# A change to a kernel

A Trainium2 kernel in raw Bass. Each change is traced through the code before it is run; then its result is given, and at the end why.

## The inputs

The reference program's inputs, by name, type and shape:

~~~text
L0_attn_x: float32 [4, 1024, 256]
L0_attn_W_in: float32 [1024, 256]
L0_attn_conv_w: float32 [512, 1, 3]
L0_attn_conv_b: float32 [512]
L0_attn_W_xproj: float32 [96, 512]
L0_attn_W_dt: float32 [512, 64]
L0_attn_b_dt: float32 [512]
L0_attn_A_log: float32 [16]
L0_attn_D: float32 [512]
L0_attn_W_out: float32 [256, 512]
L0_ffn_router_w: float32 [8, 256]
L0_ffn_router_b: float32 [8]
L0_ffn_expert_w: float32 [8, 256, 256]
L0_ffn_expert_b: float32 [8, 256]
L1_attn_wq: float32 [256, 1024]
L1_attn_wk: float32 [256, 1024]
L1_attn_wv: float32 [256, 1024]
L1_attn_wo: float32 [1024, 256]
L1_attn_proj: float32 [64, 64]
L1_attn_w1: float32 [256, 1024]
L1_attn_b1: float32 [1024]
L1_attn_w2: float32 [1024, 256]
L1_attn_b2: float32 [256]
L1_attn_g1: float32 [256]
L1_attn_beta1: float32 [256]
L1_attn_g2: float32 [256]
L1_attn_beta2: float32 [256]
L1_ffn_wqkv: float32 [2, 256, 1536]
L1_ffn_q_scale: float32 [2, 64]
L1_ffn_k_scale: float32 [2, 64]
L1_ffn_wo: float32 [2, 512, 256]
L1_ffn_ln_g: float32 [2, 256]
L1_ffn_ln_b: float32 [2, 256]
L1_ffn_w1: float32 [2, 256, 1364]
L1_ffn_b1: float32 [2, 1364]
L1_ffn_w2: float32 [2, 682, 256]
L1_ffn_b2: float32 [2, 256]
~~~

## The kernel

This version passes the check below. Parts that the changes do not touch are left out, as marked.

~~~python
import concourse.bass as bass
from concourse import mybir
from contextlib import ExitStack
import numpy as np
FP32 = mybir.dt.float32
BF16 = mybir.dt.bfloat16
ALU = mybir.AluOpType
ACT = mybir.ActivationFunctionType
AX = mybir.AxisListType
P = 128
B, L, D = 4, 1024, 256
T = B * L
KD = D // P
BLK = 512
TB = BLK // P
NBLK = T // BLK
NT = T // P
# ... lines 18 to 22 left out
H1, DH = 16, 64
FF1 = 1024
H2 = 8
INNER = H2 * DH
HID2 = int(D * 4 * 2 / 3)
MASKED = -1e30
class Turn:
    def __init__(self, pair, side):
        self.pair, self.side = pair, side
        self.i = pair * 2 + side
    def next(self):
        return Turn(self.pair, 1) if self.side == 0 else Turn(self.pair + 1, 0)
    def before(self):
        return Turn(self.pair, 0) if self.side else Turn(self.pair - 1, 1)
# ... lines 37 to 43 left out
    def __init__(self, sem, per=1, credit=0):
        self.sem, self.per, self.credit = sem, per, credit * per
    def at(self, i, k=None):
        return i * self.per + (self.credit + (self.per if k is None else k))
class Transfers:
    def __init__(self, sems, per=1, credit=0):
        self.sems, self.per, self.credit = sems, 16 * per, 16 * per * credit
    def at(self, turn, back=0):
        return turn.pair * self.per + (self.credit + self.per * (1 - back))
# ... lines 53 to 56 left out
        for sem in (c.sems if isinstance(c, Transfers) else [c.sem]):
# ... lines 58 to 67 left out
    def sb(self, name, shape, dt=FP32):
        return self.ctx.enter_context(self.nc.sbuf_tensor(f"{self.tag}_{name}", shape, dt))
# ... lines 70 to 74 left out
    def counter(self, name, per=1, credit=0):
        return Counter(self.sem(name), per, credit)
    def transfer(self, name, per=1, credit=0):
# ... lines 78 to 82 left out
    def sb(self, name, shape, dt=FP32):
        return self.memory.enter_context(self.nc.sbuf_tensor(f"{self.tag}_{name}", shape, dt))
def tiles_of(rows):
    return rows.rearrange("(t p) d -> p t d", p=P)
def block_rows(stream, turn, shift=0):
# ... lines 88 to 99 left out
def rstd_of(nc, pool, mv, rstd, eps, minus_half, n, mv_ready, eps_added, rstd_ready, i):
    pool.wait_ge(mv_ready.sem, mv_ready.at(i))
    nc.gpsimd.tensor_tensor(rstd[:, 0:n], mv[:, 0:n, 1], eps[:, 0:n], ALU.add).then_inc(eps_added.sem, 1)
    pool.wait_ge(eps_added.sem, eps_added.at(i))
    nc.gpsimd.tensor_tensor(rstd[:, 0:n], rstd[:, 0:n], minus_half[:, 0:n], ALU.pow).then_inc(rstd_ready.sem, 1)
# ... lines 105 to 109 left out
def ahead(eng, body, n=NT):
# ... lines 111 to 115 left out
def trailing(eng, body):
    for i in range(NT):
        body(Turn(i // 2, i % 2), i > 0, i < NT - 1, i < NT - 2)
def state_space_stage(nc, tag, w, src, dst, ident):
# ... lines 120 to 122 left out
    TX = TB + 1
    SLOTS = 3
    with ExitStack() as ctx:
# ... lines 126 to 133 left out
        minus_half, minus_one, eps = s.sb("minus_half", [P, TX]), s.sb("minus_one", [P, TX]), s.sb("eps", [P, TX])
# ... lines 135 to 158 left out
        consts = s.counter("consts")
# ... lines 160 to 162 left out
        sums_ready, mv_ready = s.counter("sums_ready", per=2), s.counter("mv_ready")
        eps_added, rstd_ready = s.counter("eps_added"), s.counter("rstd_ready")
        mean_turned, shift_ready = s.counter("mean_turned"), s.counter("shift_ready")
        h0_ready, res_ready = s.counter("h0_ready", credit=1), s.counter("res_ready", credit=1)
# ... lines 167 to 173 stand in the diff
        xd_made, xd_ready = s.counter("xd_made"), s.counter("xd_ready")
        bc_turned, bcT_ready = s.counter("bc_turned"), s.counter("bcT_ready")
        uT_made, uT_ready = s.counter("uT_made", per=TB), s.counter("uT_ready", per=TB)
# ... lines 177 to 196 left out
        def _(sp):
# ... lines 198 to 221 left out
            def store(k, half):
                sp.wait_ge(out_ready.sem, out_ready.at(k, half + 1))
                first = k * BLK + half * 2 * P
                sp.dma_start(tiles_of(dst[first:first + 2 * P, :]), out[:, half, :, :]).then_inc(out_sent.sems[half], 16)
# ... lines 226 to 235 left out
        def _(pool):
            give_credit(pool, res_ready, sums_odd)
            nc.gpsimd.memset(minus_half[:, :], -0.5)
            nc.gpsimd.memset(minus_one[:, :], -1.0)
            nc.gpsimd.memset(mv[:, :, :], 1.0)
            nc.gpsimd.memset(eps[:, :], EPS).then_inc(consts.sem, 1)
            pool.wait_ge(consts.sem, consts.at(0))
            def norm_factors(k):
                pool.wait_ge(mv_ready.sem, mv_ready.at(k))
                nc.gpsimd.tensor_tensor(rstd[:, :], mv[:, :, 1], eps[:, :], ALU.add).then_inc(eps_added.sem, 1)
                nc.gpsimd.tensor_tensor(shift[:, :], mv[:, :, 0], minus_one[:, :], ALU.mult).then_inc(mean_turned.sem, 1)
                pool.wait_ge(eps_added.sem, eps_added.at(k))
                nc.gpsimd.tensor_tensor(rstd[:, :], rstd[:, :], minus_half[:, :], ALU.pow).then_inc(rstd_ready.sem, 1)
# ... lines 249 to 251 left out
            def residual(k):
                pool.wait_ge(h0_ready.sem, h0_ready.at(k))
                nc.gpsimd.tensor_tensor(x[:, k % SLOTS, :, :], x[:, k % SLOTS, :, :], h0[:, :, :],
                                        ALU.add).then_inc(res_ready.sem, 1)
# ... lines 256 to 268 left out
            def add_odd(i, j):
# ... lines 270 to 274 left out
                nc.gpsimd.tensor_tensor(acc[:, k % 2, t, :], acc[:, k % 2, t, :], weighted[:, j, :], ALU.add)\
# ... lines 276 to 299 left out
        def _(act):
            give_credit(act, weighed)
            def copy_z(k, c):
                act.wait_ge(z_made.sem, z_made.at(k, c + 1))
# ... lines 304 to 311 stand in the diff
            def turn_u(k, t):
                act.wait_ge(uT_made.sem, uT_made.at(k, t + 1))
                nc.scalar.activation(uT[:, k % 2, t, :], pf[(t + 1) % 2][:, :], ACT.Copy).then_inc(uT_ready.sem, 1)
# ... lines 315 to 319 left out
            def hidden(k, d):
                act.wait_ge(tp_ready.sem, tp_ready.at(k, d + 1))
                nc.scalar.activation(hT[:, k % 2, d, 0:BLK], pf[d][:, :], ACT.Copy).then_inc(hT_ready.sem, 1)
            def hidden_after(k):
                act.wait_ge(after_tp.sem, after_tp.at(k // 2))
                nc.scalar.activation(hT[:, 0, :, BLK:BLK + 1], pf[0][:, 0:KD].unsqueeze(2), ACT.Copy).then_inc(after_hT.sem, 1)
            def u_after(k):
                act.wait_ge(after_made.sem, after_made.at(k // 2))
                nc.scalar.activation(u[:, :, BLK + 1:BLK + 2], pf[1][:, 0:CT].unsqueeze(2), ACT.Copy).then_inc(after_copied.sem, 1)
            def projected(k):
                act.wait_ge(xd_made.sem, xd_made.at(k))
                nc.scalar.activation(xd[:, :], pf[0][0:XR, :], ACT.Copy).then_inc(xd_ready.sem, 1)
            def bc_columns(k):
                act.wait_ge(bc_turned.sem, bc_turned.at(k))
                nc.scalar.activation(bcT[:, k % 2, :, :], pf[1][:, 0:TB * R].rearrange("p (t r) -> p t r", r=R),
                                     ACT.Copy).then_inc(bcT_ready.sem, 1)
# ... lines 336 to 376 left out
            def carry_over(i):
                act.wait_ge(state_ready.sem, state_ready.at(i))
                nc.scalar.activation(carry[:, i % NS, :].unsqueeze(2), state[:, i % 2, :, BLK - 1:BLK], ACT.Copy)\
                  .then_inc(carried, 1)
            def weigh(i, j):
# ... lines 382 to 384 left out
                nc.scalar.activation(weighted[:, j, :], pt[1][:, :], ACT.Copy,
# ... lines 386 to 395 left out
                last.then_inc(h0_ready.sem, 1)
            def rest_of_step(i):
                for k in range(N):
# ... lines 399 to 404 stand in the diff
                    elif r == -3:
                        act.wait_ge(abs_ready.sem, abs_ready.at(k))
                        nc.scalar.activation(work[:, :, :], work[:, :, :], ACT.Exp, scale=-1.0).then_inc(soft_steps.sem, 1)
# ... lines 408 to 413 left out
            for i in range(FIRST, END):
                if i == -15:
# ... lines 416 to 419 left out
                    nc.scalar.activation(decay[:, :], decay[:, :], ACT.Copy, scale=-1.0).then_inc(decay_ready.sem, 1)
# ... lines 421 to 440 left out
        def _(dve):
            give_credit(dve, h0_ready, out_ready, state_ready, sums_even, out_sent)
            dve.wait_ge(consts.sem, consts.at(0))
            def statistics(k):
# ... lines 445 to 456 left out
                for t in range(tiles):
                    part = slice(0, 1) if t == TB else slice(0, P)
                    last = nc.vector.bn_aggr(mv[part, t, :], sums[part, t, :])
# ... lines 460 to 467 stand in the diff
                dve.wait_ge(u_copied.sem, u_copied.at(k, c + 1))
                if c == 0:
# ... lines 470 to 475 stand in the diff
                    nc.vector.scalar_tensor_tensor(uc[:, c, :], u[:, c, tap:tap + BLK], conv_w[:, c, tap:tap + 1],
                                                   uc[:, c, :], ALU.mult, ALU.add).then_inc(conv_steps.sem, 1)
            def gate(k, c):
# ... lines 479 to 482 left out
            def output(k, half):
# ... lines 484 to 486 left out
                nc.vector.tensor_tensor(out[:, half, :, :], x[:, k % SLOTS, 2 * half:2 * half + 2, :],
                                        pf[half][:, :].rearrange("p (t d) -> p t d", d=D), ALU.add).then_inc(out_ready.sem, 1)
            def after_second_scan(i):
                for k in range(N):
# ... lines 491 to 497 left out
                    elif r == -1:
                        dve.wait_ge(soft_steps.sem, soft_steps.at(k))
                        dve.wait_ge(relu_ready.sem, relu_ready.at(k))
                        nc.vector.tensor_tensor(dt[:, k % 2, :, :], dt[:, k % 2, :, :], work[:, :, :],
                                                ALU.add).then_inc(dt_ready.sem, 1)
# ... lines 503 to 515 left out
            def scan(i, c):
# ... lines 517 to 527 left out
                nc.vector.tensor_tensor_scan(state[:, i % 2, c, :], da[:, i % 2, c, :], pu[c][:, :],
                                             carry[:, n, c:c + 1] if k % 2 else 0.0,
                                             ALU.mult, ALU.add).then_inc(state_ready.sem, 1)
            def add_even(i, j):
# ... lines 532 to 536 left out
                nc.vector.scalar_tensor_tensor(acc[:, k % 2, t, :], pt[0][:, :],
                                               bcT[:, k % 2, t, NS + i % NS:NS + i % NS + 1], acc[:, k % 2, t, :],
                                               ALU.mult, ALU.add).then_inc(sums_even.sem, 1)
# ... lines 540 to 554 left out
        def _(pe):
# ... lines 556 to 659 left out
            def product_out(k, half, t, part):
# ... lines 661 to 665 left out
                first = (2 * half + t) * P
                for c in (2 * part, 2 * part + 1):
                    last = nc.tensor.matmul(pf[half][:, t * D:(t + 1) * D], gatedT[:, c, first:first + P],
# ... lines 669 to 778 left out
def moe_stage(nc, tag, own, src, dst, ident, upcoming):
    with ExitStack() as ctx:
# ... lines 781 to 784 left out
        minus_half, eps = s.sb("minus_half", [P, TB]), s.sb("eps", [P, TB])
# ... lines 786 to 801 left out
        consts = s.counter("consts")
# ... lines 803 to 836 left out
        def _(pool):
            nc.gpsimd.memset(minus_half[:, :], -0.5)
            nc.gpsimd.memset(eps[:, :], EPS).then_inc(consts.sem, 1)
            pool.wait_ge(consts.sem, consts.at(0))
# ... lines 841 to 863 left out
        def _(dve):
# ... lines 865 to 895 left out
            def tile(turn, t):
# ... lines 897 to 900 left out
                nc.vector.tensor_tensor(acc, x[:, turn.side, t, :], bias[:, 0:D], ALU.add).then_inc(base_ready.sem, 1)
                dve.wait_ge(base_ready.sem, base_ready.at(turn.i, t + 1))
                for e in range(E):
                    if e % 2 == 0:
                        dve.wait_ge(ex_ready.sem, ex_ready.at(turn.i, t * PAIRS + e // 2 + 1))
                    nc.vector.scalar_tensor_tensor(
                        acc, ex[e // 2][:, e % 2 * D:(e % 2 + 1) * D], gate[:, turn.side, t, e:e + 1], acc,
                        ALU.mult, ALU.add).then_inc(sum_ready.sem, 1)
# ... lines 909 to 1009 left out
def linear_attention_stage(nc, tag, own, src, dst, ident, upcoming):
# ... lines 1011 to 1014 left out
    with ExitStack() as ctx:
# ... lines 1016 to 1020 left out
        minus_half, eps = s.sb("minus_half", [P, 1]), s.sb("eps", [P, 1])
# ... lines 1022 to 1031 left out
        den = s.sb("den", [P, H1])
# ... lines 1033 to 1042 left out
        consts = s.counter("consts")
# ... lines 1044 to 1049 left out
        proj_ready, exp_ready = s.counter("proj_ready", per=6), s.counter("exp_ready", per=4)
# ... lines 1051 to 1062 left out
        def _(sp):
# ... lines 1064 to 1068 left out
            for first in (Turn(0, 0), Turn(0, 1)):
                load(x[:, first.side, 0, :], rows(src, first), first, x_in.sems)
                load(keep[:, first.side, :], rows(own.w["keep"], first), first, keep_in.sems)
# ... lines 1072 to 1090 left out
            sp.wait_ge(y_ready.sem, y_ready.at(NT - 1))
            sp.dma_start(rows(dst, Turn(NT // 2 - 1, 1)), y[:, 1, :]).then_inc(y_out.sems[1], 16)
            for side in range(2):
                sp.wait_ge(y_out.sems[side], y_out.total(NT // 2))
        @block.gpsimd
        def _(pool):
# ... lines 1097 to 1100 left out
            nc.gpsimd.memset(eps[:, :], EPS).then_inc(consts.sem, 1)
            pool.wait_ge(consts.sem, consts.at(0))
            def front(turn):
                i = turn.i
                pool.wait_ge(mv_ready.sem, mv_ready.at(i))
                nc.gpsimd.tensor_tensor(rstd[:, :], mv[:, :, 1], eps[:, :], ALU.add).then_inc(eps_added.sem, 1)
                pool.wait_ge(eps_added.sem, eps_added.at(i, 1))
                nc.gpsimd.tensor_tensor(rstd[:, :], rstd[:, :], minus_half[:, :], ALU.pow).then_inc(rstd_ready.sem, 1)
# ... lines 1109 to 1113 left out
                nc.gpsimd.tensor_tensor(rstd2[:, :], rstd2[:, :], eps[:, :], ALU.add).then_inc(eps_added.sem, 1)
                pool.wait_ge(eps_added.sem, eps_added.at(i, 4))
                nc.gpsimd.tensor_tensor(rstd2[:, :], rstd2[:, :], minus_half[:, :], ALU.pow).then_inc(rstd2_ready.sem, 1)
# ... lines 1117 to 1123 left out
        def _(act):
            give_credit(act, v_ready)
            give_credit(act, attnT_ready)
            for f in range(4 * KD):
                j, g, k = f // (2 * KD), f // KD % 2, f % KD
                act.wait_ge(folded.sem, folded.at(0, f + 1))
                nc.scalar.activation(wqk[:, j, k, g * 512:(g + 1) * 512], pa[f % 2][:, :], ACT.Copy).then_inc(folded_read.sem, 1)
            def grow(turn):
                for g in range(4):
                    act.wait_ge(proj_ready.sem, proj_ready.at(turn.i, g + 1))
                    act.wait_ge(phi_ready.sem, phi_ready.at(turn.i if g >= 2 else turn.i - 1, g - 1 if g >= 2 else g + 3))
                    nc.scalar.activation(grown[:, g % 2, :], pa[g % 2][:, :], ACT.Exp).then_inc(exp_ready.sem, 1)
            def values(turn, g):
                act.wait_ge(proj_ready.sem, proj_ready.at(turn.i, 5 + g))
                heads = H1 // 2
                nc.scalar.activation(v[:, turn.side, g * heads:(g + 1) * heads, 0:DH],
                                                pa[g][:, :].rearrange("p (h d) -> p h d", d=DH), ACT.Copy).then_inc(v_ready.sem, 1)
            def body(turn, before, more, more2):
                act.wait_ge(h_ready.sem, h_ready.at(turn.i))
                act.wait_ge(y_ready.sem, y_ready.at(turn.i - 1))
                nc.scalar.activation(h_keep[:, :], h[:, turn.side, :], ACT.Copy).then_inc(kept.sem, 1)
# ... lines 1145 to 1153 left out
                for g in range(2):
                    act.wait_ge(at_ready.sem, at_ready.at(turn.i, g + 1))
                    nc.scalar.activation(
                        attnT[:, g * GP:(g + 1) * GP, :], pb[g][:, :].rearrange("p (r t) -> p r t", t=P), ACT.Copy).then_inc(attnT_ready.sem, 1)
                if more:
                    values(turn.next(), 1)
            act.wait_ge(consts.sem, consts.at(0))
# ... lines 1161 to 1165 left out
        def _(dve):
# ... lines 1167 to 1183 left out
            def features(turn):
                for g in range(4):
                    dve.wait_ge(exp_ready.sem, exp_ready.at(turn.i, g + 1))
                    nc.vector.tensor_scalar(grown[:, g % 2, :], grown[:, g % 2, :], 1.0, None, ALU.min).then_inc(min_ready.sem, 1)
                    dve.wait_ge(min_ready.sem, min_ready.at(turn.i, g + 1))
                    nc.vector.scalar_tensor_tensor(
                        qkT[:, turn.side, g // 2, g % 2 * GP:(g % 2 + 1) * GP, :],
                        pa[g % 2][:, :].rearrange("p (r t) -> p r t", t=P), 0.0,
                        grown[:, g % 2, :].rearrange("p (r t) -> p r t", t=P), ALU.max, ALU.add).then_inc(phi_ready.sem, 1)
            def residual(turn):
# ... lines 1194 to 1196 left out
                nc.vector.tensor_tensor(y[:, turn.side, :], h_keep[:, :], pt[:, 0:D], ALU.add).then_inc(y_ready.sem, 1)
            def body(turn, before, more, more2):
# ... lines 1199 to 1213 left out
                for c, (lo, hi) in enumerate(BANKS):
                    heads = 2 * (hi - lo)
                    bank = pc[c][:, 0:heads * VW].rearrange("p (h e) -> p h e", e=VW)
                    dve.wait_ge(num_ready.sem, num_ready.at(i, c + 1))
                    nc.vector.tensor_scalar(den[:, 2 * lo:2 * hi], bank[:, :, DH], 1e-6, None, ALU.add).then_inc(den_steps.sem, 1)
                    dve.wait_ge(den_steps.sem, den_steps.at(i, 2 * c + 1))
                    nc.vector.reciprocal(den[:, 2 * lo:2 * hi], den[:, 2 * lo:2 * hi]).then_inc(den_steps.sem, 1)
                    dve.wait_ge(den_steps.sem, den_steps.at(i, 2 * c + 2))
                    nc.vector.tensor_tensor(
                        attn[:, 2 * lo:2 * hi, :], bank[:, :, 0:DH],
                        den[:, 2 * lo:2 * hi].unsqueeze(2).to_broadcast([P, heads, DH]), ALU.mult).then_inc(attn_ready.sem, 1)
# ... lines 1225 to 1243 left out
            dve.wait_ge(consts.sem, consts.at(0))
# ... lines 1245 to 1253 left out
        def _(pe):
# ... lines 1255 to 1272 left out
            def queries_keys(turn):
                pe.wait_ge(hT_ready.sem, hT_ready.at(turn.i))
                for g in range(4):
# ... lines 1276 to 1284 left out
                    last.then_inc(proj_ready.sem, 1)
            def values(turn, g):
                pe.wait_ge(phi_ready.sem, phi_ready.at(turn.i, 3 + g))
                for k in range(KD):
                    last = nc.tensor.matmul(pa[g][:, :], hT[:, k, :], wv[:, k, g * 512:(g + 1) * 512],
                                            start=(k == 0), stop=(k == KD - 1))
                last.then_inc(proj_ready.sem, 1)
# ... lines 1292 to 1306 left out
            def body(turn, before, more, more2):
# ... lines 1308 to 1315 left out
                if more:
                    transposes(turn.next())
                scores_of(turn, 0)
                if more:
                    queries_keys(turn.next())
# ... lines 1321 to 1343 left out
                if more:
                    values(turn.next(), 0)
# ... lines 1346 to 1352 left out
                if more:
                    values(turn.next(), 1)
                    pe.wait_ge(hT_ready.sem, hT_ready.at(turn.next().i))
# ... lines 1356 to 1361 left out
            values(Turn(0, 0), 0)
            values(Turn(0, 0), 1)
# ... lines 1364 to 1394 left out
def ffn_stage(nc, tag, glu, own, src, shift_src, add_src, out_flat, out_padded, norm_out, ident, upcoming):
# ... lines 1396 to 1398 left out
    with ExitStack() as ctx:
# ... lines 1400 to 1402 left out
        minus_half, eps = s.sb("minus_half", [P, TB]), s.sb("eps", [P, TB])
        x = s.sb("x", [P, 2, TB, D])
        xs = s.sb("xs", [P, 2, TB, D]) if shift_src else x
        add = s.sb("add", [P, 2, TB, D]) if add_src is not None else None
# ... lines 1407 to 1419 left out
        consts = s.counter("consts")
# ... lines 1421 to 1441 left out
        def _(sp):
            def load(turn):
# ... lines 1444 to 1450 left out
                if add_src is not None:
                    sp.dma_start(add[:, turn.side, :, :], flat_rows(add_src, turn)).then_inc(x_in.sems[turn.side], 16)
# ... lines 1453 to 1479 left out
        def _(pool):
            nc.gpsimd.memset(minus_half[:, :], -0.5)
            nc.gpsimd.memset(eps[:, :], EPS).then_inc(consts.sem, 1)
            pool.wait_ge(consts.sem, consts.at(0))
            def front(turn):
                rstd_of(nc, pool, mv, rstd, eps, minus_half, TB, mv_ready, eps_added, rstd_ready, turn.i)
            def body(turn, more):
                if more:
                    front(turn.next())
# ... lines 1489 to 1491 left out
                first = nc.gpsimd.tensor_tensor(res[:, :, :], x[:, turn.side, :, :], b2_all, ALU.add)
                if add is None:
                    first.then_inc(res_ready.sem, 1)
                else:
                    first.then_inc(res_part.sem, 1)
                    pool.wait_ge(res_part.sem, res_part.at(turn.i))
                    nc.gpsimd.tensor_tensor(res[:, :, :], res[:, :, :], add[:, turn.side, :, :], ALU.add).then_inc(res_ready.sem, 1)
                if norm_out:
                    rstd_of(nc, pool, ymv, yrstd, eps, minus_half, TB, ymv_ready, yeps_added, yrstd_ready, turn.i)
# ... lines 1501 to 1528 left out
        def _(dve):
# ... lines 1530 to 1540 left out
            def hidden(turn):
                dve.wait_ge(tp_ready.sem, tp_ready.at(turn.i))
                for k in range(KD):
                    last = nc.vector.tensor_scalar(hT[:, k, :], tp[k][:, :], gain[:, k:k + 1], offset[:, k:k + 1],
                                                   ALU.mult, ALU.add)
                last.then_inc(hT_ready.sem, 1)
            def body(turn, more):
                if more:
                    front(turn.next())
                if glu:
                    for m, width in enumerate(widths):
# ... lines 1552 to 1554 left out
                        nc.vector.scalar_tensor_tensor(
                            act[0:width, m, :], up[2 * (m % 2)][0:width, :], b1[0:width, 0, m:m + 1],
                            gel[0:width, m % 2, :], ALU.add, ALU.mult).then_inc(act_ready.sem, 1)
                if more:
                    hidden(turn.next())
                dve.wait_ge(res_ready.sem, res_ready.at(turn.i))
                dve.wait_ge(y_out.sems[turn.side], y_out.at(turn, back=1))
                for t in range(TB):
                    dve.wait_ge(dn_ready.sem, dn_ready.at(turn.i, t + 1))
                    nc.vector.tensor_tensor(y[:, turn.side, t, :], res[:, t, :], dn[t % 2][:, 0:D], ALU.add).then_inc(y_ready.sem, 1)
# ... lines 1565 to 1575 left out
        def _(pe):
# ... lines 1577 to 1584 left out
            def body(turn, more):
# ... lines 1586 to 1605 left out
                if more:
                    transposes(turn.next())
# ... lines 1608 to 1630 left out
class WindowWeights(Weights):
    def __init__(self, nc, memory, tag, w, shared, first):
        super().__init__(nc, memory, tag)
        self.w, self.total, self.shared, self.first = w, 16 * 8, shared, first
        self.wqkv = self.sb("wqkv", [P, KD, 3 * INNER])
        self.wo = self.sb("wo", [P, H2 // 2, D])
        self.scales = self.sb("scales", [P, 4 * DH])
    def load(self, sp):
        w = self.w
        if self.first:
# ... lines 1641 to 1643 left out
        for at, vec in ((0, "q_scale"), (1, "k_scale")):
# ... lines 1645 to 1650 left out
def window_attention_stage(nc, tag, own, src, dst, ident, upcoming):
    PR = H2 // 2
    with ExitStack() as ctx:
        s = Scope(nc, ctx, tag)
# ... lines 1655 to 1661 stand in the diff
        squares = s.sb("squares", [P, 2, INNER])
        ss, rn = s.sb("ss", [P, 2, H2]), s.sb("rn", [P, 2, 2, H2])
        straight, turned = s.sb("straight", [P, 2, INNER]), s.sb("turned", [P, 2, INNER])
        rotated = s.sb("rotated", [P, 2, INNER])
# ... lines 1666 to 1668 left out
        v = s.sb("v", [P, 2, H2, DH])
        highest, nbias = s.sb("highest", [P, 2, 2, 2]), s.sb("nbias", [P, 2, 2, 2])
        probs = s.sb("probs", [P, H2, 2 * P])
        den, rden = s.sb("den", [P, H2]), s.sb("rden", [P, H2])
        probsT = s.sb("probsT", [P, H2, 2, P])
# ... lines 1674 to 1679 left out
        po = s.ps("po", [P, 512])
        pt = s.ps("pt", [P, 512])
        consts = s.counter("consts")
        x_in, res_in = s.transfer("x_in", per=3), s.transfer("res_in")
# ... lines 1684 to 1690 stand in the diff
        qkt_ready = s.counter("qkt_ready", per=2, credit=1)
        qT_ready, kT_ready = s.counter("qT_ready"), s.counter("kT_ready")
        st_ready, max_ready, nb_ready = s.counter("st_ready", per=4), s.counter("max_ready", per=4), s.counter("nb_ready", per=2)
        exp_ready = s.counter("exp_ready", per=8, credit=1)
        pt_ready = s.counter("pt_ready", per=4)
        p_even, p_odd = s.counter("p_even", per=2), s.counter("p_odd", per=2)
        ot_made, rden_ready, oT_ready = s.counter("ot_made"), s.counter("rden_ready"), s.counter("oT_ready", credit=1)
# ... lines 1698 to 1703 left out
        def _(sp):
            def row(turn):
                at = turn.i * P + turn.pair // (NT // 2 // B)
# ... lines 1707 to 1719 left out
            for first in (Turn(0, 0), Turn(0, 1)):
                start(first, load(first))
                start_residual(first)
            upcoming.load(sp)
            def body(turn, before, more, more2):
# ... lines 1725 to 1728 left out
                if before:
                    sp.wait_ge(y_ready.sem, y_ready.at(turn.i - 1))
                    store(turn.before())
                    if more:
                        start_residual(turn.next())
            trailing(sp, body)
            sp.wait_ge(y_ready.sem, y_ready.at(NT - 1))
            store(Turn(NT // 2 - 1, 1))
            for side in range(2):
                sp.wait_ge(y_out.sems[side], y_out.total(NT // 2))
        @block.gpsimd
        def _(pool):
# ... lines 1741 to 1747 stand in the diff
                nc.gpsimd.tensor_tensor(table[:, turn.side, :], raw[:, turn.side, :], scales[:, :],
                                                       ALU.mult).then_inc(table_ready.sem, 1)
            def rotation(turn):
                for j in range(2):
# ... lines 1752 to 1759 stand in the diff
                if more2:
                    front(Turn(turn.pair + 1, turn.side))
            pool.wait_ge(own.loaded, own.total)
# ... lines 1763 to 1767 left out
        def _(act):
            give_credit(act, hT_ready, sq_ready, v_ready, exp_ready, rows_ready)
            act.wait_ge(consts.sem, consts.at(0))
            def hidden(turn):
                act.wait_ge(tp_ready.sem, tp_ready.at(turn.i))
# ... lines 1773 to 1779 stand in the diff
                nc.scalar.activation(qT[:, :, :], pp[0][:, :].rearrange("p (r t) -> p r t", t=P), ACT.Copy).then_inc(qT_ready.sem, 1)
            def values(turn):
                act.wait_ge(proj_ready.sem, proj_ready.at(turn.i, 3))
                nc.scalar.activation(v[:, turn.side, :, :], pa[0][:, :].rearrange("p (h d) -> p h d", d=DH),
                                                ACT.Copy).then_inc(v_ready.sem, 1)
            def exps(turn, g, j):
                act.wait_ge(nb_ready.sem, nb_ready.at(turn.i, g + 1))
                for r in range(2):
                    head = 4 * g + 2 * r + j
                    nc.scalar.activation(
                        probs[:, head, :], sc[j][:, r, :], ACT.Exp, bias=nbias[:, g, j, r:r + 1],
                        scale=rn[:, turn.side, 0, head:head + 1], accum_out=den[:, head:head + 1]).then_inc(exp_ready.sem, 1)
            def columns(turn, g):
                act.wait_ge(pt_ready.sem, pt_ready.at(turn.i, 2 * g + 1))
                nc.scalar.activation(probsT[:, 4 * g:4 * g + 4:2, :, :],
                                               pp[0][:, :].rearrange("p (r s t) -> p r s t", r=2, t=P), ACT.Copy).then_inc(p_even.sem, 1)
            def widen(turn):
                act.wait_ge(rden_ready.sem, rden_ready.at(turn.i))
                nc.scalar.activation(wide[:, :].rearrange("p (h d) -> p h d", d=DH),
                                     rden[:, :].unsqueeze(2).to_broadcast([P, H2, DH]), ACT.Copy).then_inc(wide_ready.sem, 1)
            def reciprocal_rows(turn):
                act.wait_ge(spread_made.sem, spread_made.at(turn.i))
# ... lines 1802 to 1825 stand in the diff
            hidden(first)
            square(first, 0)
            square(first, 1)
# ... lines 1829 to 1842 stand in the diff
                def of_table(at, width):
                    return table[:, turn.side, at:at + width].unsqueeze(1).to_broadcast([P, H2, width])
                def heads(a):
                    return a.rearrange("p (h d) -> p h d", d=DH)
                nc.vector.tensor_tensor(heads(straight[:, j, :]), heads(pa[j][:, :]), of_table(j * DH, DH), ALU.mult)
                for a in range(2):
                    last = nc.vector.tensor_tensor(heads(turned[:, j, :])[:, :, a * half:(a + 1) * half],
# ... lines 1850 to 1860 stand in the diff
                nc.vector.tensor_tensor(
                    k_unit[:, :].rearrange("p (h d) -> p h d", d=DH),
                    rotated[:, 1, :].rearrange("p (h d) -> p h d", d=DH),
                    rn[:, turn.side, 1, :].unsqueeze(2).to_broadcast([P, H2, DH]), ALU.mult).then_inc(k_unit_ready.sem, 1)
            def maxima(turn, g):
                mask = masks[:, 2 if turn.side else 0 if turn.i % (L // P) == 0 else 1, :]
                for j in range(2):
                    dve.wait_ge(st_ready.sem, st_ready.at(turn.i, 2 * g + j + 1))
                    for r in range(2):
                        last = nc.vector.tensor_tensor_reduce(sc[j][:, r, :], sc[j][:, r, :], mask, 1.0, -3e38,
                                                              ALU.add, ALU.max, highest[:, g, j, r:r + 1])
                    last.then_inc(max_ready.sem, 1)
                dve.wait_ge(rn_ready.sem, rn_ready.at(turn.i))
                dve.wait_ge(max_ready.sem, max_ready.at(turn.i, 2 * g + 2))
                nc.vector.scalar_tensor_tensor(
                    nbias[:, g, :, :], highest[:, g, :, :], -1.0,
                    rn[:, turn.side, 0, 4 * g:4 * g + 4].rearrange("p (r j) -> p j r", j=2), ALU.mult, ALU.mult).then_inc(nb_ready.sem, 1)
# ... lines 1878 to 1884 left out
            def output(turn):
                dve.wait_ge(ot_made.sem, ot_made.at(turn.i))
# ... lines 1887 to 1889 left out
            def residual(turn):
                dve.wait_ge(out_ready.sem, out_ready.at(turn.i))
                dve.wait_ge(res_in.sems[turn.side], res_in.at(turn))
# ... lines 1893 to 1920 stand in the diff
            output(Turn(NT // 2 - 1, 1))
            residual(Turn(NT // 2 - 1, 1))
        @block.tensor
        def _(pe):
# ... lines 1925 to 1927 left out
            pe.wait_ge(consts.sem, consts.at(0))
# ... lines 1929 to 1935 left out
            def project(turn, g):
# ... lines 1937 to 1940 left out
                elif g == 1:
                    pe.wait_ge(rot_ready.sem, rot_ready.at(turn.i - 1, 2))
                    pe.wait_ge(sq_ready.sem, sq_ready.at(turn.i - 1, 2))
                else:
                    pe.wait_ge(rot_ready.sem, rot_ready.at(turn.i, 1))
                    pe.wait_ge(sq_ready.sem, sq_ready.at(turn.i, 1))
# ... lines 1947 to 1949 left out
                last.then_inc(proj_ready.sem, 1)
            def scores(turn, g):
# ... lines 1952 to 1955 left out
                for j in range(2):
                    if g == 0:
                        pe.wait_ge(exp_ready.sem, exp_ready.at(i - 1, 6 + 2 * j))
                    else:
                        pe.wait_ge(exp_ready.sem, exp_ready.at(i, 2 + 2 * j))
# ... lines 1961 to 1967 left out
            def columns(turn, g):
                i = turn.i
                for j in range(2):
                    pe.wait_ge(exp_ready.sem, exp_ready.at(i, 4 * g + 2 * j + 2))
# ... lines 1972 to 1997 left out
            def weighted(turn, g):
# ... lines 1999 to 2009 left out
                if g:
                    last.then_inc(ot_made.sem, 1)
# ... lines 2012 to 2026 left out
            def body(turn, before, more, more2):
                if more:
                    transposes(turn.next())
                scores(turn, 0)
                if before:
                    spread_reciprocals(turn.before(), True)
                if more:
                    project(turn.next(), 0)
                    project(turn.next(), 1)
                scores(turn, 1)
                columns(turn, 0)
                if more:
                    project(turn.next(), 2)
                if before:
                    output(turn.before(), turn.next() if more else None)
                columns(turn, 1)
                weighted(turn, 0)
                if more:
                    heads_to_rows(turn.next(), turn)
                weighted(turn, 1)
            first = Turn(0, 0)
            transposes(first)
            project(first, 0)
            project(first, 1)
            project(first, 2)
            heads_to_rows(first, None)
            trailing(pe, body)
            spread_reciprocals(Turn(NT // 2 - 1, 1), False)
            output(Turn(NT // 2 - 1, 1), None)
# ... lines 2056 to 2068 left out
def window_masks():
    t, j = np.arange(P)[:, None], np.arange(P)[None, :]
    own, before = np.where(j <= t, 0.0, MASKED), np.where(j >= t, 0.0, MASKED)
    none = np.full((P, P), MASKED)
    return np.concatenate([own, none, own, before, before, own], axis=1).astype(np.float32)
# ... lines 2074 to 2126 left out
def laid_out(inputs):
# ... lines 2128 to 2134 left out
    keep = np.ones((NT, P, 1), np.float32)
    keep[L // P - 1::L // P] = 0
    a.update(ident=np.eye(P, dtype=np.float32), rank=np.arange(E, 0, -1).astype(np.float32), causal=np.triu(np.ones((P, P), np.float32)),
             keep=keep.reshape(T, 1), tables=rotary_tables(), masks=window_masks())
# ... lines 2139 to 2150 left out
~~~

## The check

Each version is built for the chip and then run in the instruction-level simulator with its race detector on. The run must end, and the outputs must be finite and agree with the reference within bounds. A version can fail by a data race, a semaphore race, a deadlock, NaN or inf, wrong values, a read of memory that it has not written, or a refusal by the build. The simulator fills memory that was never written with NaN and refuses most reads of bytes that still belong to an earlier tile.

## Change 1, to the kernel above

~~~diff
--- before.py
+++ after.py
@@ -167,7 +167,7 @@
         tp_ready, hT_ready = s.counter("tp_ready", per=KD), s.counter("hT_ready", per=KD)
         after_tp, after_hT = s.counter("after_tp"), s.counter("after_hT")
         after_made, after_copied = s.counter("after_made"), s.counter("after_copied")
-        edge_ready = s.counter("edge_ready")
+        edge_ready, left_ready = s.counter("edge_ready"), s.counter("left_ready")
         u_made, u_copied = s.counter("u_made", per=CT), s.counter("u_copied", per=CT)
         z_made, z_copied, z_ready = s.counter("z_made", per=TB), s.counter("z_copied", per=TB), s.counter("z_ready")
         conv_steps, uc_ready = s.counter("conv_steps", per=2 * CT), s.counter("uc_ready")
@@ -304,8 +304,8 @@
                 nc.scalar.activation(z[:, c, :], pf[c % 2][:, :], ACT.Copy).then_inc(z_copied.sem, 1)
             def copy_u(k, c):
                 act.wait_ge(u_made.sem, u_made.at(k, c + 1))
-                if c == 0:
-                    act.wait_ge(edge_ready.sem, edge_ready.at(k))
+                if c == 0 and k % 2:
+                    act.wait_ge(left_ready.sem, left_ready.at(k // 2))
                 nc.scalar.activation(uc[:, c, :], pf[c % 2][:, :], ACT.Identity, bias=conv_b[:, c:c + 1],
                                      scale=conv_w[:, c, 1:2])
                 nc.scalar.activation(u[:, c, 1:BLK + 1], pf[c % 2][:, :], ACT.Copy).then_inc(u_copied.sem, 1)
@@ -399,6 +399,8 @@
                     r = i - k * NS
                     if r == -17:
                         normalised(k)
+                    elif r == -13 and k % 2:
+                        nc.scalar.activation(u[:, :, 0:1], u[:, :, BLK:BLK + 1], ACT.Copy).then_inc(left_ready.sem, 1)
                     elif r == -8:
                         act.wait_ge(conv_steps.sem, conv_steps.at(k))
                         nc.scalar.activation(uc[:, :, :], uc[:, :, :], ACT.Silu).then_inc(uc_ready.sem, 1)
@@ -460,8 +462,7 @@
                 last.then_inc(mv_ready.sem, 1)
             def edges(k):
                 if k % 2:
-                    nc.vector.memset(u[:, :, BLK + 1:BLK + 2], 0.0)
-                    nc.vector.tensor_copy(u[:, :, 0:1], u[:, :, BLK:BLK + 1]).then_inc(edge_ready.sem, 1)
+                    nc.vector.memset(u[:, :, BLK + 1:BLK + 2], 0.0).then_inc(edge_ready.sem, 1)
                 else:
                     nc.vector.memset(u[:, :, 0:1], 0.0).then_inc(edge_ready.sem, 1)
             def convolve(k, c):
@@ -470,6 +471,8 @@
                     dve.wait_ge(edge_ready.sem, edge_ready.at(k))
                     if k % 2 == 0:
                         dve.wait_ge(after_copied.sem, after_copied.at(k // 2))
+                    else:
+                        dve.wait_ge(left_ready.sem, left_ready.at(k // 2))
                 for tap in (0, 2):
                     if tap:
                         dve.wait_ge(conv_steps.sem, conv_steps.at(k, 2 * c + 1))
@@ -1655,7 +1658,7 @@
         s.adopt(own)
         wqkv, wo, scales = own.wqkv, own.wo, own.scales
         masks = own.shared.masks
-        minus_half = s.sb("minus_half", [P, H2])
+        minus_half, ss_kept = s.sb("minus_half", [P, 2, H2]), s.sb("ss_kept", [P, 2, H2])
         x, xs = s.sb("x", [P, 2, D]), s.sb("xs", [P, 2, D])
         raw, table = s.sb("raw", [P, 2, 4 * DH]), s.sb("table", [P, 2, 4 * DH])
         hT = s.sb("hT", [P, KD, P])
@@ -1684,7 +1687,8 @@
         table_ready = s.counter("table_ready")
         tp_ready, hT_ready = s.counter("tp_ready"), s.counter("hT_ready", credit=1)
         proj_ready, sq_ready = s.counter("proj_ready", per=3), s.counter("sq_ready", per=2, credit=1)
-        ss_steps, rn_ready = s.counter("ss_steps", per=4, credit=1), s.counter("rn_ready", per=2, credit=1)
+        ss_steps, rn_ready = s.counter("ss_steps", per=2, credit=1), s.counter("rn_ready", credit=1)
+        kept_ready = s.counter("kept_ready")
         rot_ready, sum_ready = s.counter("rot_ready", per=2, credit=1), s.counter("sum_ready", per=2, credit=1)
         k_unit_ready = s.counter("k_unit_ready")
         v_ready = s.counter("v_ready", credit=1)
@@ -1741,7 +1745,7 @@
             give_credit(pool, sum_ready, rn_ready)
             nc.gpsimd.memset(kT[:, :, :, :], 0.0)
             nc.gpsimd.memset(v[:, :, :, :], 0.0)
-            nc.gpsimd.memset(minus_half[:, :], -0.5).then_inc(consts.sem, 1)
+            nc.gpsimd.memset(minus_half[:, :, :], -0.5).then_inc(consts.sem, 1)
             pool.wait_ge(consts.sem, consts.at(0))
             def front(turn):
                 pool.wait_ge(x_in.sems[turn.side], x_in.at(turn))
@@ -1752,8 +1756,10 @@
                     pool.wait_ge(rot_ready.sem, rot_ready.at(turn.i, j + 1))
                     pool.wait_ge(qkt_ready.sem, qkt_ready.at(turn.i - 1, j + 1))
                     nc.gpsimd.tensor_tensor(rotated[:, j, :], straight[:, j, :], turned[:, j, :], ALU.add).then_inc(sum_ready.sem, 1)
-                    pool.wait_ge(ss_steps.sem, ss_steps.at(turn.i, 2 * j + 2))
-                    nc.gpsimd.tensor_tensor(rn[:, turn.side, j, :], ss[:, j, :], minus_half[:, :], ALU.pow).then_inc(rn_ready.sem, 1)
+                pool.wait_ge(ss_steps.sem, ss_steps.at(turn.i))
+                nc.gpsimd.tensor_scalar(ss_kept[:, :, :], ss[:, :, :], 1e-24, None, ALU.max).then_inc(kept_ready.sem, 1)
+                pool.wait_ge(kept_ready.sem, kept_ready.at(turn.i))
+                nc.gpsimd.tensor_tensor(rn[:, turn.side, :, :], ss_kept[:, :, :], minus_half[:, :, :], ALU.pow).then_inc(rn_ready.sem, 1)
             def body(turn, before, more, more2):
                 if more:
                     rotation(turn.next())
@@ -1773,7 +1779,7 @@
                 nc.scalar.activation(hT[:, :, :], pt[:, 0:KD * P].rearrange("p (k t) -> p k t", t=P), ACT.Copy).then_inc(hT_ready.sem, 1)
             def square(turn, j):
                 act.wait_ge(proj_ready.sem, proj_ready.at(turn.i, j + 1))
-                act.wait_ge(ss_steps.sem, ss_steps.at(turn.i - 1, 2 * j + 1))
+                act.wait_ge(ss_steps.sem, ss_steps.at(turn.i - 1, j + 1))
                 nc.scalar.activation(squares[:, j, :], pa[j][:, :], ACT.Square).then_inc(sq_ready.sem, 1)
             def queries(turn):
                 act.wait_ge(qkt_ready.sem, qkt_ready.at(turn.i, 1))
@@ -1802,24 +1808,23 @@
                 nc.scalar.activation(rden_rows[:, :, :], pp[0][:, :].rearrange("p (r t) -> p r t", t=P),
                                      ACT.Copy).then_inc(rows_ready.sem, 1)
             def body(turn, before, more, more2):
+                if before:
+                    act.wait_ge(ot_made.sem, ot_made.at(turn.i - 1))
+                    values(turn)
                 if more:
                     hidden(turn.next())
                 if before:
-                    widen(turn.before())
-                    act.wait_ge(ot_made.sem, ot_made.at(turn.i - 1))
-                    values(turn)
+                    reciprocal_rows(turn.before())
                 exps(turn, 0, 0)
-                if before:
-                    reciprocal_rows(turn.before())
+                exps(turn, 0, 1)
                 if more:
                     square(turn.next(), 0)
-                exps(turn, 0, 1)
-                if more:
                     square(turn.next(), 1)
                 columns(turn, 0)
                 exps(turn, 1, 0)
                 exps(turn, 1, 1)
                 columns(turn, 1)
+                widen(turn)
                 if more:
                     queries(turn.next())
             first = Turn(0, 0)
@@ -1829,14 +1834,13 @@
             queries(first)
             values(first)
             trailing(act, body)
-            widen(Turn(NT // 2 - 1, 1))
             reciprocal_rows(Turn(NT // 2 - 1, 1))
         @block.vector
         def _(dve):
             give_credit(dve, ss_steps, rot_ready, oT_ready, y_ready, y_out)
             dve.wait_ge(consts.sem, consts.at(0))
             def rotate(turn, j):
-                dve.wait_ge(sq_ready.sem, sq_ready.at(turn.i, j + 1))
+                dve.wait_ge(proj_ready.sem, proj_ready.at(turn.i, j + 1))
                 dve.wait_ge(table_ready.sem, table_ready.at(turn.i))
                 dve.wait_ge(sum_ready.sem, sum_ready.at(turn.i - 1, j + 1))
                 half = DH // 2
@@ -1850,11 +1854,11 @@
                                                    heads(pa[j][:, :])[:, :, (1 - a) * half:(2 - a) * half],
                                                    of_table((2 + j) * DH + a * half, half), ALU.mult)
                 last.then_inc(rot_ready.sem, 1)
-                if j == 0:
-                    dve.wait_ge(rn_ready.sem, rn_ready.at(turn.i - 1))
-                nc.vector.tensor_reduce(ss[:, j, :], heads(squares[:, j, :]), AX.X, ALU.add).then_inc(ss_steps.sem, 1)
-                dve.wait_ge(ss_steps.sem, ss_steps.at(turn.i, 2 * j + 1))
-                nc.vector.tensor_scalar(ss[:, j, :], ss[:, j, :], 1e-24, None, ALU.max).then_inc(ss_steps.sem, 1)
+            def square_sums(turn, j):
+                dve.wait_ge(sq_ready.sem, sq_ready.at(turn.i, j + 1))
+                dve.wait_ge(rn_ready.sem, rn_ready.at(turn.i - 1))
+                nc.vector.tensor_reduce(ss[:, j, :], squares[:, j, :].rearrange("p (h d) -> p h d", d=DH),
+                                        AX.X, ALU.add).then_inc(ss_steps.sem, 1)
             def unit_keys(turn):
                 dve.wait_ge(rn_ready.sem, rn_ready.at(turn.i))
                 dve.wait_ge(sum_ready.sem, sum_ready.at(turn.i))
@@ -1893,28 +1897,31 @@
                 dve.wait_ge(y_out.sems[turn.side], y_out.at(turn, back=1))
                 nc.vector.tensor_tensor(y[:, turn.side, :], x[:, turn.side, :], pt[:, 0:D], ALU.add).then_inc(y_ready.sem, 1)
             def body(turn, before, more, more2):
-                i = turn.i
                 maxima(turn, 0)
-                if more:
-                    rotate(turn.next(), 0)
                 if before:
                     output(turn.before())
+                if more:
+                    rotate(turn.next(), 0)
+                    rotate(turn.next(), 1)
                 maxima(turn, 1)
                 if more:
-                    rotate(turn.next(), 1)
+                    square_sums(turn.next(), 0)
+                    square_sums(turn.next(), 1)
                 columns(turn, 0)
                 if before:
                     residual(turn.before())
+                dve.wait_ge(exp_ready.sem, exp_ready.at(turn.i))
+                nc.vector.reciprocal(rden[:, :], den[:, :]).then_inc(rden_ready.sem, 1)
+                if more:
+                    unit_keys(turn.next())
                 columns(turn, 1)
-                if more:
-                    unit_keys(turn.next())
-                dve.wait_ge(exp_ready.sem, exp_ready.at(i))
-                nc.vector.reciprocal(rden[:, :], den[:, :]).then_inc(rden_ready.sem, 1)
                 if more:
                     keys(turn.next())
             first = Turn(0, 0)
             rotate(first, 0)
             rotate(first, 1)
+            square_sums(first, 0)
+            square_sums(first, 1)
             unit_keys(first)
             keys(first)
             trailing(dve, body)
~~~

### Trace

1. The hunks, in order.
 - State space counters: `left_ready` is added (per 1, credit 0).
 - `copy_u`: the wait on `edge_ready` at c == 0 is dropped; for odd k a wait on `left_ready.at(k // 2)` comes instead.
 - ACT `rest_of_step`: at r == -13 with odd k, an ACT copy `u[:, :, BLK]` to `u[:, :, 0]`.
 - `edges`: the odd branch keeps only the memset of column BLK+1, which now increments `edge_ready`.
 - `convolve`: odd k also waits on `left_ready`.
 - Window stage: `minus_half` becomes [P,2,H2]; `ss_kept` is new; `ss_steps` per 4 to 2, `rn_ready` per 2 to 1, `kept_ready` new.
 - Pool: one max and one pow over both j. ACT and DVE bodies are reordered; `square_sums` is split from `rotate`.

2. Counter arithmetic: `at(i,k)` = i*per + credit*per + (per or k). For `left_ready`, `at(k // 2)` is 1 for k=1, 2 for k=3, 4 for k=7. The increment runs once per odd k, so the values agree. `edge_ready.at(k)` = k+1, with one increment per k in both branches. Closed.

3. Does the left copy read column BLK of block k-1 and not of k? It is issued at r = -13 of odd k, and `copy_u(k, 0)` waits for it. `u[:, c, BLK]` of block k-1 was written by `copy_u(k-1, c)` on the same ACT. The copy has no semaphore wait before it. The Trainium skill (VectorE page) reports a ScalarE accumulator output read stale as the next op's scale, so neighbours matter. The writes of `copy_u(k-1, ·)` belong to a block NS steps earlier on ACT (NS apparently 16 or so, since r spans -17 to -1). Between them ACT waits `conv_steps.at(k-1)` at r = -8 of k-1. DVE's convolution reads u after `u_copied.at(k-1, c+1)`, so conv_steps complete implies every u_copied of k-1 complete. ACT's earlier wait therefore covers the copy's reads.

4. Who still reads `u[:, :, 0]` of block k-1 when the copy writes it? The tap-0 convolution of k-1, on DVE. `conv_steps.at(k-1)` = all 2*CT steps, awaited at r=-8 of k-1, which is before r=-13 of k when NS is at least 6. DVE's memset of column 0 for the even k-1 preceded the convolution through `edge_ready.at(k-1)`. Ordered.

5. Column 0's next writer: `edges(k+1)` memsets column 0 on DVE, after tap-0 of block k on the same queue; `convolve` issued its conv_steps there. Does DVE await them? Tap 2 waits for `conv_steps.at(k, 2*c+1)`, so each tap-0 read completed. The copy itself was awaited by DVE through `left_ready` in `convolve(k, 0)`. Closed.

6. `copy_u` without `edge_ready`: was that wait protecting anything else? It protected column BLK of k-1 from being overwritten before the DVE copy; the copy is now on ACT and awaited by `left_ready`. For even k, `edges` touches only column 0, and `copy_u` writes 1..BLK. The reads of columns 1..BLK by block k-1's convolution (tap 2 reads 2..BLK+1) finished by `conv_steps.at(k-1)`, awaited by ACT at r=-8. `uc` reuse also needs ordering. Could uc of k-1 still be read by DVE when `copy_u(k)` writes it? Some readers of `uc` are in left-out lines, such as the turn to uT on PE. ACT's `turn_u(k-1)` waits `uT_made`, a PE read of uc, so that is on ACT. Any DVE reader is not printed.

7. `edges(k)` odd: memset column BLK+1, written earlier by ACT `u_after(k-1)`, with `after_copied` awaited by DVE in `convolve(k-1, 0)`. Tap-2 reads of column BLK+1 by convolve(k-1) are DVE's own; ACT awaits them through `conv_steps.at(k-1)` at r = -8, and DVE awaits ACT's later `soft_steps` of k-1 before the memset. For k even, `u_after(k)` on ACT overwrites column BLK+1 that block k-1 read and memset: conv_steps of k-1 awaited by ACT. `after_made` is PE-driven; r=-8 of k-1 precedes. Closed.

8. Does the position of the -13 branch shadow an existing branch, or come after `copy_u(k, 0)` on ACT? The branch is an `elif` after r == -17; lines 408 to 413 and 421 to 440 are left out, so where `copy_u(k, ·)` is issued is not shown. A copy_u issued before the copy in ACT's queue would deadlock. r = -13 precedes -8 where conv_steps are awaited, and `copy_u` must lie between roughly -13 and -8. The loop calls `rest_of_step` somewhere in the step. No other branch visible takes -13. Not decided by printed lines.

9. Window operands. `tensor_scalar` on Pool with max over SBUF `ss` to `ss_kept`: SBUF only, allowed. Three-dimensional shapes agree: rn[:, side, :, :] is [P,2,H2]. `minus_half` is memset in full. Legal.

10. `ss`: written by `square_sums`, DVE, gated by `rn_ready.at(i-1)`: credit 1, so for i=0 it is 1, given by credit. Pool waits `ss_steps.at(i)` = 2i+4 (credit 2 + 2). With i=0: credit 2 plus 2 reduces = 4. rn_ready of i-1 implies the max finished reading ss. `ss_kept` rewriting: the previous pow read it on Pool; DVE's reduces for i waited on rn_ready(i-1), and Pool's max waits on them. Ordered.

11. `squares[:, j]`: ACT `square(i, j)` waits `ss_steps.at(i-1, j+1)` = 2(i-1)+2+j+1, the j-th reduce of i-1. Correct.

12. `rn[side]` for turn i+1 overwrites turn i-1's. Readers: `exps(i-1)` on ACT and `maxima(i-1)` on DVE, unit_keys(i-1). Pool's pow waits ss_steps(i+1), from DVE `square_sums` after maxima(i,1). maxima(i,1) awaits st_ready(i), from PE scores(i,1), which awaited exp_ready(i,4): exps of i-1 finished. nbias of i-1 was consumed by exps through nb_ready. Closed.

13. `rotate` now waits proj_ready, not sq_ready: DVE and ACT could read the bank `pa[j]` together. The old code's `sq_ready` wait ordered DVE's reads of pa[j] after ACT's Square read of pa[j]. Now `rotate(turn, j)` and `square(turn, j)` both wait only on `proj_ready.at(turn.i, j + 1)`. The PSUM page of the Trainium skill states that ScalarE read with VectorE read of one bank × quadrant raises PSUM_COLLISION on 20/20 executes, reads against reads included.

14. Is another edge ordering them? For turn 0: ACT `hidden(first)`, `square(first, 0)`; DVE `rotate(first, 0)` with waits proj_ready 1, table_ready, sum_ready credit. Nothing links square to rotate; both start when pa[0] is projected and the table is ready. In steady state ACT does square after exps(i,0,1); DVE's rotate after maxima(i,0) and output: no link either. So pa[0] is read by two engines without order. Whether the simulator's detector counts two reads as a bank conflict is the question; the check lists races and the chip rule covers it, but a memory race detector usually concerns at least one write.

15. Does the passing code read one bank from two engines unordered? `features` reads pa after exp_ready, which follows ACT's read: ordered. In the SSM, `copy_u` reads are on ACT alone. The MoE part is unprinted. `scan` reads pu on DVE; `add_even` reads pt[0], ACT `weigh` reads pt[1]: deliberately split banks. In window `exps` reads sc[j] after nb_ready. Every printed pair is ordered, consistent with a bank rule being enforced.

16. PE overwriting pa: project(g=0) waits are left out; g=1 waits rot_ready and sq_ready at i-1, g=2 waits rot_ready(i,1) and sq_ready(i,1), so both readers are covered. Values then read pa[0] on ACT with v_ready.

17. Deadlock of the new window order. ACT body i: values(i) waits ot_made(i-1), PE weighted(i-1,1) done. `reciprocal_rows(i-1)` waits spread_made(i-1) from PE `spread_reciprocals(i-1)`, after scores(i,0), which needs exp_ready(i-1) and wide of i-1; widen(i-1) is at ACT's end of i-1, after rden. DVE's reciprocal of i-1 follows columns(i-1,0) and waits exp_ready(i-1). ACT columns(1) needs PE columns(i,1), which needs exps and output(i-1): oT_ready from DVE output(i-1), which precedes rotate. DVE output(i-1) waits ot_made and perhaps rows_ready, supplied before exps(i). But DVE maxima(i,0) only needs PE scores(i,0). PE project(i+1,2) waits sq_ready(i+1,1) and rot_ready; ACT squares precede columns(0). DVE square_sums waits sq_ready(i+1,2), ACT after exps(i,0,1), which needs nb_ready from maxima(i,0). No cycle appears.

18. `den` and rden: exps(i+1) rewrites den after DVE's reciprocal; ACT widen(i) waits rden_ready(i). `rden` overwritten by reciprocal(i+1) after exps(i+1), which follow widen(i) on ACT. Ordered.

19. Weighing: semaphore values and lifetimes close, and no cycle is found. The one exposed defect is the unordered two-engine read of `pa[j]`, removed with the `sq_ready` wait in `rotate`. It concerns the bank as the chip rules it, on the first turn already. The forecast is a PSUM bank conflict, with the chance left that read pairs are not reported.

Verdict before the run: it fails with a data race (chance of passing: 35 in 100).

### Result

The version failed with a data race.

~~~text
PsumBankConflict: PSUM bank conflict (core 0): DVE READ(win0_pa0) and the earlier Activation READ(win0_pa0) both use PSUM bank 0, partitions 0-31, and nothing orders them: the earlier instruction is Activation instruction #1332 and engine DVE is only synchronized with Activation instructions through #1331.
Prior Instruction I-24627 : ACT Activation wait:S[win0_ss_steps]>=1 out=[dt.float32@win0_squares_set:[[1024, 128], [1, 512]]] in=[dt.float32@win0_pa0_set:[[512, 128], [1, 512]], 0, 1, 0] func=ActivationFunctionType.Square  update:S[win0_sq_ready]++1
Current Instruction I-25690 : DVE TensorTensor wait:S[win0_sum_ready]>=1 out=[dt.float32@win0_straight_set:[[1024, 128], [1, 512]]] in=[dt.float32@win0_pa0_set:[[512, 128], [1, 512]], dt.float32@win0_table_set:[[512, 128], [0, 8], [1, 64]]] op=AluOpType.mult 
~~~

## Trying a fix

Step 13 found it: I-24627, ACT's Square, and I-25690, DVE's straight multiply, both read win0_pa0, bank 0. DVE is synchronized with Activation only through #1331, one short of #1332. The multiply must again wait for sq_ready, which keeps the split sums and new order.

~~~diff
--- before.py
+++ after.py
@@ -1841,5 +1841,5 @@
             dve.wait_ge(consts.sem, consts.at(0))
             def rotate(turn, j):
-                dve.wait_ge(proj_ready.sem, proj_ready.at(turn.i, j + 1))
+                dve.wait_ge(sq_ready.sem, sq_ready.at(turn.i, j + 1))
                 dve.wait_ge(table_ready.sem, table_ready.at(turn.i))
                 dve.wait_ge(sum_ready.sem, sum_ready.at(turn.i - 1, j + 1))
~~~

The square itself waits for proj_ready, so sq_ready orders rotate after both the projection and ACT's read of pa[j]. No count changes. The new edge closes no visible cycle: squares of the next turn follow exps(turn, 0, 1), which need only maxima(turn, 0), issued before rotate, while output(before) needs rows that ACT makes earlier. The remaining risk is a second fault behind left-out lines, such as reuse of uc in the state space stage or of pp and pt. Chance of passing: 80 in 100.

The patched version passed the check.

The patched version passed. The patch cures the fault, and the pass confirms that the restored wait closes no cycle; it was not run on a chip. It takes back one line of the change, so `rotate` no longer overlaps `square` on a bank. The code shows another place: `square` could follow `rot_ready`. The forecast's "needs rows that ACT makes earlier" rests on left-out lines of `output`. No hunk was tested alone.

## Why change 1 failed

The deciding rule, in both the message and the PSUM page of the Trainium skill, is that two engines may not use one bank and quadrant together, reads included. Before the change the `sq_ready` wait at the head of `rotate` kept DVE's reads behind ACT's.

A run on a chip could be harmed: that page measures mostly wrong data for the colliding readers. This kernel was not run on a chip.

The trace in hindsight. The forecast before the run was right, by the right cause. Step 13 decided it, and step 14 tested for another edge.

One wording in step 13 is false: "both wait only on `proj_ready.at(turn.i, j + 1)`". `square` also waits on `ss_steps`, and `rotate` on `table_ready` and `sum_ready`, as step 14 partly lists; none orders the pair.

The result settles the doubt of steps 14 and 19: two reads are reported. The patched version passed, which supports the no-cycle finding of step 17 with the `sq_ready` wait back in `rotate`.

Step 3's "NS apparently 16 or so" and step 8's place for `copy_u` were guesses. Step 6's "Any DVE reader is not printed" is false: `convolve` prints a DVE read of `uc`, which ACT's wait on `conv_steps` covers; any further DVE reader stays open. Step 15's "The MoE part is unprinted" is false too, since the DVE reads of `ex` in `tile` are printed.

Step 17's "DVE maxima(i,0) only needs PE scores(i,0)" is false: `maxima` also waits on `rn_ready.at(turn.i)`, which `unit_keys` has awaited earlier on DVE, so no cycle follows. Step 17's `oT_ready` need rests on left-out lines, and step 15's "Every printed pair is ordered" went beyond the printed waits for `pf`.

To carry over. When a wait on another engine's finished read is replaced by a wait on the producer, check whether both engines still read the same PSUM bank and quadrant. Two reads there need an order as well.
